# A change to a kernel

A Trainium2 kernel in Tile for eight cores. Each change is traced through the code before it is run; then its result is given, and at the end why.

## The inputs

From the reference program:

~~~python
kernel_name = 'mk_perceiver_d1_seqx_r4_8b0b00'
~~~

The reference program's inputs, by name, type and shape, before any split over the cores:

~~~text
x: bfloat16 [128, 32, 256]
ctx_1024: bfloat16 [128, 257, 256]
mask_BxSxS2_ff0: bfloat16 [128, 32, 257]
L0_xattn_Wq: bfloat16 [256, 256]
L0_xattn_bq: bfloat16 [256]
L0_xattn_Wk: bfloat16 [256, 256]
L0_xattn_bk: bfloat16 [256]
L0_xattn_Wv: bfloat16 [256, 256]
L0_xattn_bv: bfloat16 [256]
L0_xattn_Wo: bfloat16 [256, 256]
L0_xattn_bo: bfloat16 [256]
L0_attn_W_in: bfloat16 [784, 256]
L0_attn_conv_w: bfloat16 [768, 4]
L0_attn_conv_b: bfloat16 [768]
L0_attn_A_param: bfloat16 [16]
L0_attn_dt_bias: bfloat16 [16]
L0_attn_W_out: bfloat16 [256, 256]
L0_ffn_w_router: bfloat16 [8, 256]
L0_ffn_w_gate: bfloat16 [8, 256, 704]
L0_ffn_w_up: bfloat16 [8, 256, 704]
L0_ffn_w_down: bfloat16 [8, 704, 256]
~~~

## The kernel

This version passes the check below. Parts that the changes do not touch are left out, as marked.

~~~python
from concourse import mybir
import concourse.bass as bass
BF = mybir.dt.bfloat16
F32 = mybir.dt.float32
FR = mybir.dt.float32r
I32 = mybir.dt.int32
AF = mybir.ActivationFunctionType
ALU = mybir.AluOpType
AX = mybir.AxisListType
CORES = ("core_a", "core_b", "hbm")
NB = 16
S = 32
T = 257
D = 256
H = 16
E = 8
INTER = 704
DA = D + 24
def input_shard_spec():
    return {
        "x": (CORES, None, None),
        "ctx_1024": (CORES, None, None),
        "mask_BxSxS2_ff0": (CORES, None, None),
    }
def kernel(tc, ins, outs):
    nc = tc.nc
    ins = {k: v[tuple(slice(None) for _ in v.shape)] for k, v in ins.items()}
    out = outs[0][:, :, :]
    fast = False
    with tc.sbuf_pool(name="const", bufs=1) as cp, \
         tc.sbuf_pool(name="work", bufs=2) as wp:
        dp = tc.alloc_tile_pool(name="dram", bufs=1, space=bass.MemoryType.DRAM)
        pc_ = tc.alloc_tile_pool(name="pc", bufs=1, space=bass.MemoryType.PSUM)
        pa = tc.alloc_tile_pool(name="pa", bufs=3, space=bass.MemoryType.PSUM)
        ap_ = tc.alloc_tile_pool(name="att", bufs=1)
        qp = tc.alloc_tile_pool(name="qbs", bufs=1)
        su = tc.alloc_tile_pool(name="su", bufs=1, side="right")
        ps = tc.alloc_tile_pool(name="ps", bufs=2, space=bass.MemoryType.PSUM)
        po = tc.alloc_tile_pool(name="po", bufs=1, space=bass.MemoryType.PSUM)
        nc.scalar.preload_act_table_set("natural_log_exp_and_others")
        banks = {"a": (pa, "a"), "s": (ps, "s"), "o": (po, "o"), "c0": (pc_, "c0"), "c1": (pc_, "c1")}
        def PT(name, tag, dt=F32):
            pool, tg = banks[tag]
            return pool.tile([128, 512 if dt == F32 else 1024], dt, name=name, tag=tg)
        x_sb = su.tile([128, 4, D], BF, name="x_sb")
# ... lines 46 to 48 left out
        def load_w(k):
            wn[k] = su.tile([128, 2, D], BF, name="n_" + k)
            nc.sync.dma_start(out=wn[k][:], in_=ins[k].rearrange("(a p) c -> p a c", p=128))
        ctxs = {}
        msk = ap_.tile([128, 4, T], BF, name="msk")
        def load_ctx(b):
            ctxs[b] = ap_.tile([128, 2, D], BF, name="ctx", tag="ctx", bufs=6)
            nc.sync.dma_start(out=ctxs[b][:], in_=ins["ctx_1024"][b, 0:256, :].rearrange("(t p) c -> p t c", p=128))
        def load_mrep(b):
            m = wp.tile([128, T], BF, name="mrep", tag="mrep", bufs=1)
            for h in range(4):
                nc.sync.dma_start(out=m[32 * h:32 * h + 32, :], in_=ins["mask_BxSxS2_ff0"][b])
            return m
        bq_sb = cp.tile([128, 2], BF, name="bq_sb")
        bv_sb = cp.tile([128, 2], BF, name="bv_sb")
        bo_sb = cp.tile([128, 2], BF, name="bo_sb")
        ctxl = su.tile([16, D], BF, name="ctxl")
# ... lines 66 to 81 left out
        bo_rep = su.tile([128, D], BF, name="bo_rep")
# ... lines 83 to 85 left out
        win = su.tile([128, 6, D], BF, name="win")
        nc.sync.dma_start(out=win[:], in_=ins["L0_attn_W_in"][0:768, :].rearrange("(a p) c -> p a c", p=128))
        wdt = su.tile([16, D], BF, name="wdt")
        nc.sync.dma_start(out=wdt[:], in_=ins["L0_attn_W_in"][768:784, :])
        load_ctx(5)
        convw = cp.tile([128, 6, 4], BF, name="convw")
        convb = cp.tile([128, 6], BF, name="convb")
# ... lines 93 to 95 left out
        ap_rep = cp.tile([128, H], BF, name="ap_rep")
        dtb_rep = cp.tile([128, H], BF, name="dtb_rep")
        nc.sync.dma_start(out=ap_rep[:], in_=ins["L0_attn_A_param"].partition_broadcast(128))
        nc.sync.dma_start(out=dtb_rep[:], in_=ins["L0_attn_dt_bias"].partition_broadcast(128))
        wout = su.tile([128, 2, D], BF, name="wout")
        nc.sync.dma_start(out=wout[:], in_=ins["L0_attn_W_out"].rearrange("(a p) c -> p a c", p=128))
        wr = su.tile([8, D], BF, name="wr")
        nc.sync.dma_start(out=wr[:], in_=ins["L0_ffn_w_router"])
        wg = cp.tile([128, E, 2, INTER], BF, name="wg")
        wu = cp.tile([128, E, 2, INTER], BF, name="wu")
        wd = cp.tile([128, E, 6, D], BF, name="wd")
        def load_e(e):
            nc.sync.dma_start(out=wg[:, e, :, :], in_=ins["L0_ffn_w_gate"][e].rearrange("(a p) n -> p a n", p=128))
            nc.sync.dma_start(out=wu[:, e, :, :], in_=ins["L0_ffn_w_up"][e].rearrange("(a p) n -> p a n", p=128))
            nc.sync.dma_start(out=wd[:, e, 0:5, :], in_=ins["L0_ffn_w_down"][e, 0:640, :].rearrange("(a p) n -> p a n", p=128))
            nc.sync.dma_start(out=wd[64:128, e, 5, :], in_=ins["L0_ffn_w_down"][e, 640:704, :])
        ones_f = su.tile([128, 128], BF, name="ones_f")
        nc.gpsimd.memset(ones_f[:], 1.0)
        ident = cp.tile([128, 128], BF, name="ident")
        nc.gpsimd.affine_select(out=ident[:], in_=ones_f[:, 0:128], pattern=[[-1, 128]], compare_op=ALU.is_equal,
                                fill=0.0, base=0, channel_multiplier=1)
        ident32 = cp.tile([128, 128], F32, name="ident32")
        nc.gpsimd.affine_select(out=ident32[:], in_=ones_f[:], pattern=[[-1, 128]], compare_op=ALU.is_equal,
                                fill=0.0, base=0, channel_multiplier=1)
        zero_f = su.tile([128, 1], F32, name="zero_f")
        nc.gpsimd.memset(zero_f[:], 0.0)
        eps_c = cp.tile([128, 1], F32, name="eps_c")
        nc.gpsimd.memset(eps_c[:], 1e-5)
        ones_c = cp.tile([128, 1], F32, name="ones_c")
        nc.gpsimd.memset(ones_c[:], 1.0)
        sel8 = cp.tile([128, 2, 4], F32, name="sel8")
        sel8a = su.tile([128, 2, 4], F32, name="sel8a")
# ... lines 128 to 131 left out
        selh = cp.tile([128, 8], F32, name="selh")
        nc.gpsimd.tensor_copy(out=selh[:].rearrange("p (h g) -> p g h", g=2), in_=sel8[:])
        sel4 = cp.tile([128, 4, 8, S], BF, name="sel4")
        nc.gpsimd.affine_select(out=sel4[:], in_=ones_f[:, 0:1].unsqueeze(2).unsqueeze(3).to_broadcast([128, 4, 8, S]),
                                pattern=[[-S, 4], [0, 8], [-1, S]], compare_op=ALU.is_equal, fill=0.0, base=0, channel_multiplier=1)
        btri = cp.tile([128, 4, S], F32, name="btri")
        btria = su.tile([128, 4, S], F32, name="btria")
# ... lines 139 to 142 left out
        ones_b = cp.tile([128, 128], BF, name="ones_b")
        nc.gpsimd.memset(ones_b[:], 1.0)
        prev_b = cp.tile([128, 128], BF, name="prev_b")
        nc.gpsimd.affine_select(out=prev_b[:], in_=ones_b[:], pattern=[[1, 128]], compare_op=ALU.is_gt,
                                fill=0.0, base=0, channel_multiplier=-1)
        row0_i = wp.tile([128, 2, E], I32, name="row0_i", tag="row0_i", bufs=1)
        nc.gpsimd.iota(row0_i[:], pattern=[[0, 2], [128, E]], base=0, channel_multiplier=0)
        row0 = cp.tile([128, 2, E], F32, name="row0")
        nc.gpsimd.tensor_copy(out=row0[:], in_=row0_i[:])
        slot_i = wp.tile([128, 256], mybir.dt.int32, name="slot_i", tag="tl", bufs=1)
        nc.gpsimd.iota(slot_i[:], pattern=[[1, 256]], base=1, channel_multiplier=0)
        slot = cp.tile([128, 256], BF, name="slot")
        nc.gpsimd.tensor_copy(out=slot[:], in_=slot_i[:])
        utri = cp.tile([S, S], FR, name="utri")
        nc.gpsimd.affine_select(out=utri[:], in_=ones_f[0:S, 0:S], pattern=[[-1, S]], compare_op=ALU.is_gt,
                                fill=0.0, base=0, channel_multiplier=1)
        causal = cp.tile([S, S], F32, name="causal")
        nc.gpsimd.affine_select(out=causal[:], in_=ones_f[0:S, 0:S], pattern=[[1, S]], compare_op=ALU.is_ge,
                                fill=0.0, base=0, channel_multiplier=-1)
        later = cp.tile([S, S], FR, name="later")
        nc.gpsimd.tensor_scalar(out=later[:], in0=causal[:], scalar1=30000.0, scalar2=-30000.0, op0=ALU.mult, op1=ALU.add)
        vbuf = []
        for n in range(4):
            v = cp.tile([128, 2, 4, 65], BF, name="vbuf%d" % n)
            nc.gpsimd.memset(v[:, :, :, 64:65], 1.0)
            vbuf.append(v)
        def tpose(dst, srcs):
            n = len(srcs)
            k = srcs[0].shape[0]
            pt = PT("pt", dst or "a", BF)
            for j, s_ in enumerate(srcs):
                nc.tensor.transpose(pt[:, j * k:(j + 1) * k], s_, ident[0:k, 0:k])
            return pt[:, 0:n * k].rearrange("p (n k) -> p n k", n=n)
        def tpose_hl(hi, lo, src, pt=None, tag="a"):
            if pt is None:
                pt = PT("pt32", tag)
            for j in range(2):
                nc.tensor.transpose(pt[:, j * 128:(j + 1) * 128], src[:, j * 128:(j + 1) * 128], ident32[:])
            v = pt[:, 0:256].rearrange("p (n k) -> p n k", n=2)
            nc.scalar.copy(out=hi, in_=v)
            nc.vector.tensor_tensor(out=lo, in0=v, in1=hi, op=ALU.subtract)
        def tpose_f(dst, src, tag, eng=None):
            pt = PT("pt32", tag)
            for j in range(2):
                nc.tensor.transpose(pt[:, j * 128:(j + 1) * 128], src[:, j * 128:(j + 1) * 128], ident32[:])
            v = pt[:, 0:256].rearrange("p (n k) -> p n k", n=2)
            if eng is None:
                nc.scalar.copy(out=dst, in_=v)
            else:
                eng.tensor_copy(out=dst, in_=v)
        def wT(name, src, na, perm=False, tag="a", dt=BF, pool=None, act=False):
            t = (pool or cp).tile([128, 2, na * 128], dt, name=name)
            for j in range(2):
                pt = tpose(tag, [src[:, a, j * 128:(j + 1) * 128] for a in range(na)])
                cpy = nc.scalar.copy if act else nc.vector.tensor_copy
                if perm:
                    for a in range(na):
                        cpy(
                            out=t[:, j, a * 128:(a + 1) * 128].rearrange("p (g h d) -> p g h d", g=2, h=4),
                            in_=pt[:, a, :].rearrange("p (h g d) -> p g h d", g=2, h=4))
                else:
                    cpy(out=t[:, j, :].rearrange("p (n k) -> p n k", n=na), in_=pt)
            return t
        def ln_stats(mv, src):
            st = wp.tile([128, 6], F32, name="st", tag="ln_st", bufs=4)
            nc.vector.bn_stats(out=st[:], in_=src)
            nc.vector.bn_aggr(out=mv, in_=st[:])
        def ln_rstd(rs, mv, n):
            nc.scalar.activation(out=rs[:, 1, :], in_=mv[:, :, 1], func=AF.Ln, bias=eps_c[:])
            nc.scalar.activation(out=rs[:, 0, :], in_=rs[:, 1, :], func=AF.Exp, scale=-0.5)
        def ln_apply(dst, src, mv, rs):
            nc.vector.tensor_scalar(out=dst, in0=src, scalar1=mv[:, 0:1], scalar2=rs,
                                    op0=ALU.subtract, op1=ALU.mult)
        xmv = cp.tile([128, 4, 2], F32, name="xmv")
        xrs = cp.tile([128, 2, 4], F32, name="xrs")
        xhT = su.tile([128, 2, 4, 128], FR, name="xhT")
        bq4 = cp.tile([128, 2], F32, name="bq4")
        qs = ap_.tile([128, 2, 512], FR, name="qs")
        def norm_x(i, tag, eng):
            xh = wp.tile([128, D], F32, name="xh", tag="h2")
            ln_apply(xh[:], x_sb[:, i, :], xmv[:, i, :], xrs[:, 0, i:i + 1])
            tpose_f(xhT[:, :, i, :], xh, tag, eng)
        def proj_q(lo, hi, tag):
            c = slice(lo * 128, hi * 128)
            for j in range(2):
                pq = PT("pq", tag)
                for n in range(2):
                    nc.tensor.matmul(pq[:, 0:(hi - lo) * 128], lhsT=wqT[:, n, j * 128:(j + 1) * 128],
                                     rhs=xhT[:, n, lo:hi, :].rearrange("p a b -> p (a b)"), start=(n == 0), stop=(n == 1))
                if lo == 0:
                    nc.vector.tensor_scalar(out=qs[:, j, c], in0=pq[:, 0:(hi - lo) * 128], scalar1=0.25, scalar2=bq4[:, j:j + 1], op0=ALU.mult, op1=ALU.add)
                else:
                    nc.scalar.activation(out=qs[:, j, c], in_=pq[:, 0:(hi - lo) * 128], func=AF.Identity, scale=0.25, bias=bq4[:, j:j + 1])
# ... lines 236 to 243 left out
        def build_qb(i, again=None):
            if again:
                qbs[i] = qb = again.tile([128, 2, 4, 8, S], FR, name="qbf", tag="qbf")
            else:
                qbs[i] = qb = qp.tile([128, 2, 4, 8, S], FR, name="qb%d" % i)
# ... lines 249 to 258 left out
        ctxlT = su.tile([128, 2, 16], BF, name="ctxlT")
        klT = cp.tile([128, 2, 18], FR, name="klT")
        kls = ap_.tile([128, 2, 4, 4, 32], FR, name="kls")
# ... lines 262 to 292 left out
        vlr = ap_.tile([128, NB, 64], BF, name="vlr")
        mlast = ap_.tile([128, 4, 4], F32, name="mlast")
        dall = ap_.tile([128, 4, 16], F32, name="dall")
        wl = {}
        def late_setup():
# ... lines 298 to 302 left out
            vl4 = su.tile([16, 4, 64], BF, name="vl4")
            nc.vector.tensor_copy(out=vl4[:].rearrange("b h (g d) -> b g h d", g=4), in_=pv[0:16, 0:256].rearrange("b (g h d) -> b g h d", g=4, h=4))
            vld = dp.tile([4, 16, 64], BF, name="vld")
# ... lines 306 to 315 left out
            wf = su.tile([128, 2, 24], FR, name="wf")
# ... lines 317 to 320 left out
            ones_r = su.tile([128, 128], FR, name="ones_r")
# ... lines 322 to 325 left out
            wfc = su.tile([128, 2, 24], FR, name="wfc")
            wfh = su.tile([128, 2, 2, 24], BF, name="wfh")
# ... lines 328 to 332 left out
            def aug(name, src, m):
                t = cp.tile([128, 2, D + m], FR, name=name)
                for j in range(2):
                    pt = tpose("c1", [src[:, a, j * 128:(j + 1) * 128] for a in range(2)])
                    nc.vector.tensor_copy(out=t[:, j, 0:D].rearrange("p (n k) -> p n k", n=2), in_=pt)
                pa2 = PT("pa2", "c1")
                for j in range(2):
                    for n in range(4):
                        nc.tensor.matmul(pa2[:, j * m:(j + 1) * m], lhsT=src[:, n % 2, j * 128:(j + 1) * 128], rhs=wfh[:, n // 2, n % 2, 0:m],
                                         start=(n == 0), stop=(n == 3))
                nc.vector.tensor_copy(out=t[:, :, D:], in_=pa2[:, 0:2 * m].rearrange("p (j m) -> p j m", j=2))
                return t
            woA = aug("woA", wn["L0_xattn_Wo"], 24)
            wl["woA"] = woA
            bvf = su.tile([128, 4], FR, name="bvf")
# ... lines 348 to 353 left out
            bo_eff = su.tile([128, DA], F32, name="bo_eff")
# ... lines 355 to 368 left out
            std = su.tile([128, 4], F32, name="std")
# ... lines 370 to 374 left out
            winT = cp.tile([128, 2, 768], BF, name="winT")
# ... lines 376 to 384 left out
        def ctx_t(b):
            pt = tpose(None, [ctxs[b][:, t, j * 128:(j + 1) * 128] for j in range(2) for t in range(2)])
            cT = wp.tile([128, 2, 256], BF, name="cT", tag="cT")
            nc.vector.tensor_copy(out=cT[:].rearrange("p j (t k) -> p (j t) k", t=2), in_=pt)
            st_cT[b] = cT
        def proj_k(b):
            cT = st_cT[b]
            pk = PT("pk2", "a")
            for j in range(2):
                for k in range(2):
                    nc.tensor.matmul(pk[:, j * 256:(j + 1) * 256], lhsT=wkT[:, k, j * 128:(j + 1) * 128], rhs=cT[:, k, :],
                                     start=(k == 0), stop=(k == 1))
            kT = wp.tile([128, 2, 256], FR, name="kT", tag="kT")
            nc.scalar.copy(out=kT[:].rearrange("p j t -> p (j t)"), in_=pk[:])
            st_kT[b] = kT
        def proj_v(b):
            cT = st_cT.pop(b)
            pv = PT("pv2", "a")
            for t in range(2):
                for k in range(2):
                    nc.tensor.matmul(pv[:, t * 256:(t + 1) * 256], lhsT=cT[:, k, t * 128:(t + 1) * 128], rhs=wvT[:, k, :],
                                     start=(k == 0), stop=(k == 1))
            nc.scalar.copy(out=vbuf[b % 4][:, :, :, 0:64], in_=pv[:].rearrange("p (t g d) -> p t g d", t=2, g=4))
        def chunk_state(i):
            if i not in st_ch:
                st_ch[i] = (wp.tile([128, 4, 4], BF, name="pl", tag="pl"),
                            wp.tile([128, 2, 4, 2, 16], F32, name="orw", tag="orw"),
                            dall[:, i, :].rearrange("p (a b c) -> p a b c", a=2, b=4))
            return st_ch[i]
        def scores(b, g):
            i, bb, j = b // 4, b % 4, g // 2
            if g == 0:
                st_pr[b] = wp.tile([128, 4, T], BF, name="pr", tag="pr", bufs=1)
# ... lines 418 to 423 left out
            nm = wp.tile([128, 1], F32, name="nm", tag="nm", bufs=6)
            sm_ = wp.tile([128, T], F32, name="sm_", tag="sm_", bufs=1)
# ... lines 426 to 428 left out
        def probs_t(b, c):
            pr = st_pr[b]
            if c == 0:
                st_ptl[b] = wp.tile([128, 2, 4, 128], BF, name="ptl", tag="ptl", bufs=3)
            pt = tpose(None, [pr[:, 2 * c + n // 2, (n % 2) * 128:(n % 2) * 128 + 128] for n in range(4)])
            nc.scalar.copy(out=st_ptl[b][:, :, 2 * c:2 * c + 2, :].rearrange("p t g k -> p g t k"),
                           in_=pt.rearrange("p (g t) k -> p g t k", g=2))
        def last_keys(i, b0=0):
            pl = chunk_state(i)[0]
            sp = PT("spl", "s")
            for j in range(2):
                nc.tensor.matmul(sp[:, j * 128:(j + 1) * 128], lhsT=kls[:, j, i].rearrange("p a b -> p (a b)"),
                                 rhs=qs[:, j, i * 128:(i + 1) * 128], start=True, stop=True)
            tl = wp.tile([128, 2, 4, 32], F32, name="tl", tag="tl", bufs=1)
            nc.vector.transpose(out=tl[:].rearrange("p a b c -> p (a b c)"), in_=sp[:, 0:256])
            sl = wp.tile([128, 4, 2, 2], F32, name="sl", tag="sl")
            for bb in range(b0, 4):
                nc.vector.tensor_scalar(out=sl[:, bb], in0=tl[:, :, bb, 2 * bb:2 * bb + 2], scalar1=mlast[:, i, bb:bb + 1], scalar2=None, op0=ALU.add)
            nc.scalar.activation(out=pl[:, b0:, :], in_=sl[:, b0:].rearrange("p b j g -> p b (j g)"), func=AF.Exp)
        def pe_mask(b):
            return b < 4 or b >= 13
        def scores_t(b, t):
            i, bb = b // 4, b % 4
            if t == 0:
                st_ptl[b] = wp.tile([128, 2, 4, 128], BF, name="ptl", tag="ptl", bufs=3)
# ... lines 454 to 466 left out
        def exp_mask(i):
            st_em[i] = wp.tile([128, 2, 128], BF, name="em", tag="em")
            pt = tpose(None, [msk[:, i, t * 128:(t + 1) * 128] for t in range(2)])
            nc.scalar.activation(out=st_em[i][:], in_=pt, func=AF.Exp)
# ... lines 471 to 487 left out
        xb = cp.tile([128, 4, DA], F32, name="xb")
        x1 = cp.tile([128, 4, DA], F32, name="x1")
        x2 = x1
        y0T = cp.tile([128, 2, S], F32, name="y0T")
        identr = cp.tile([128, 128], FR, name="identr")
        nc.gpsimd.tensor_copy(out=identr[:], in_=ident32[:])
        def cb_(i):
            return "c0" if i % 2 == 0 else "c1"
        def chunk_end(i):
            pl, orw, dsum = st_ch[i]
            pvl = wp.tile([128, 2, 4, 2, 16], F32, name="pvl", tag="pvlw", bufs=1)
# ... lines 499 to 501 left out
            rd = wp.tile([128, 16], F32, name="rd", tag="rd")
# ... lines 503 to 505 left out
            on = wp.tile([128, 16, 16], FR, name="on", tag="on")
# ... lines 507 to 510 left out
            oT = wp.tile([128, 2, 4 * S], FR, name="oT", tag="oT", bufs=1)
# ... lines 512 to 520 left out
            if t == 0:
                st_mv[p] = wp.tile([128, 2, 2], F32, name="mv", tag="ln_mv")
            ln_stats(st_mv[p][:, t, :], x1[:, i, 0:D])
            yield
        st_mv, st_rn = {}, {}
        def pair_end(p):
            rs = wp.tile([128, 2, 2], F32, name="rs", tag="ln_rs")
            ln_rstd(rs, st_mv[p], 2)
            yield
            z = wp.tile([128, 4, 2, H], F32, name="z", tag="z")
            for t in range(2):
                nc.vector.scalar_tensor_tensor(out=z[:, 0, t, :], in0=x1[:, 2 * p + t, D + 8:DA], scalar=rs[:, 0, t:t + 1], in1=dtb_rep[:],
                                               op0=ALU.mult, op1=ALU.add)
            yield
            nc.scalar.activation(out=z[:, 1], in_=z[:, 0], func=AF.Abs)
            nc.scalar.activation(out=z[:, 2], in_=z[:, 1], func=AF.Exp, scale=-1.0)
            nc.scalar.activation(out=z[:, 3], in_=z[:, 2], func=AF.Ln, bias=1.0)
            yield
            nc.vector.scalar_tensor_tensor(out=z[:, 0], in0=z[:, 0], scalar=0.0, in1=z[:, 3], op0=ALU.max, op1=ALU.add)
            nc.vector.tensor_tensor(out=z[:, 1], in0=z[:, 0], in1=ap_rep[:].unsqueeze(1).to_broadcast([128, 2, H]), op=ALU.mult)
            yield
            pc = PT("pc", "c0")
            btf = btri[:].rearrange("p a b -> p (a b)")
            nc.tensor.matmul(pc[:, 0:32], lhsT=btf, rhs=z[:, 1].rearrange("p a b -> p (a b)"), start=True, stop=True)
            yield
            en = wp.tile([128, 2, 2, H], F32, name="en", tag="en")
            nc.scalar.activation(out=en[:, 0].rearrange("p a b -> p (a b)"), in_=pc[:, 0:32], func=AF.Exp, scale=-1.0)
            yield
            pc2 = PT("pc2", "c0")
            nc.tensor.matmul(pc2[:, 0:32], lhsT=btf, rhs=en[:, 0].rearrange("p a b -> p (a b)"), start=True, stop=True)
            yield
            nc.vector.reciprocal(out=en[:, 1].rearrange("p a b -> p (a b)"), in_=pc2[:, 0:32])
            st_rn[p] = wp.tile([128, 2, H, 16], FR, name="rnorm", tag="rn", bufs=1)
            for t in range(2):
                nc.vector.tensor_tensor(out=st_rn[p][:, t], in0=en[:, 0, t].unsqueeze(2).to_broadcast([128, H, 16]),
                                        in1=en[:, 1, t].unsqueeze(2).to_broadcast([128, H, 16]), op=ALU.mult)
            yield
        h2T0 = cp.tile([128, 2, 2, S], BF, name="h2T0")
        amat0 = cp.tile([S, H], F32, name="amat0")
        def first():
            pl, orw, dsum = st_ch[0]
            rd = wp.tile([128, 2, 2], F32, name="rd0", tag="rd0")
            nc.vector.tensor_tensor(out=rd[:], in0=dsum[:, :, 0, :], in1=pl[:, 0, :].rearrange("p (j g) -> p j g", j=2), op=ALU.add)
            nc.vector.reciprocal(out=rd[:], in_=rd[:])
            on = wp.tile([128, 2, 2, 16], FR, name="on0", tag="on0", bufs=1)
# ... lines 566 to 569 left out
            oT = wp.tile([128, 2, S], FR, name="oT0", tag="oT0", bufs=1)
# ... lines 571 to 577 left out
            xf = wp.tile([S, DA], F32, name="xf0", tag="xf0", bufs=1)
            nc.vector.tensor_tensor(out=xf[:], in0=pw[0:S, 0:DA], in1=xb[0:S, 0, :], op=ALU.add)
            st = wp.tile([S, 6], F32, name="st0", tag="st0")
            mv = wp.tile([S, 2], F32, name="mv0", tag="mv0")
            rs = wp.tile([S, 2], F32, name="rs0", tag="rs0")
# ... lines 583 to 598 left out
            z = wp.tile([S, 4, H], F32, name="z0", tag="z0", bufs=1)
# ... lines 600 to 610 left out
        def ssm():
            sp2 = tc.alloc_tile_pool(name="ssmp", bufs=1, side="right", reuse_waits="tile")
            y_all = sp2.tile([128, 8, 2 * S], F32, name="y_all")
            winT = wl["winT"]
            y_mine = sp2.tile([128, 2 * S], F32, name="y_mine")
            xp = sp2.tile([128, 6, S + 3], F32, name="xp")
            nc.gpsimd.memset(xp[:, :, 0:3], 0.0)
            al = sp2.tile([S, H, S], FR, name="al")
# ... lines 619 to 626 left out
            acc = sp2.tile([128, 6, S], F32, name="acc")
            tmp = sp2.tile([128, 6, S], F32, name="tmpc")
            cv = sp2.tile([128, 6, S], F32, name="cv")
            bv_ = sp2.tile([128, 2, S], FR, name="bv_")
# ... lines 631 to 644 left out
            cb = sp2.tile([128, 2, 8, S], FR, name="cb")
# ... lines 646 to 654 left out
            lm = sp2.tile([S, H, S], F32, name="lm")
# ... lines 656 to 661 left out
            xs = sp2.tile([S, D], F32, name="xs")
# ... lines 663 to 671 left out
            mm = sp2.tile([S, H, S], F32, name="mm")
# ... lines 673 to 678 left out
            ysb = sp2.tile([S, D], F32, name="ysb")
# ... lines 680 to 694 left out
        def pair_tail(p):
# ... lines 696 to 701 left out
            oyT = wp.tile([128, 2, 2, 4, S], FR, name="oyT", tag="oyT", bufs=1)
# ... lines 703 to 707 left out
            for t in range(2):
                pw = PT("pw2", "c0" if t else "c1")
                for n in range(2):
                    nc.tensor.matmul(pw[:, 0:D + 8], lhsT=oyT[:, t, n].rearrange("p b s -> p (b s)"), rhs=woutA[:, n, :], start=(n == 0), stop=(n == 1))
                nc.vector.tensor_tensor(out=x2[:, 2 * p + t, 0:D + 8], in0=pw[:, 0:D + 8], in1=x1[:, 2 * p + t, 0:D + 8], op=ALU.add)
            yield
        st_r = {}
        NG = [8, 4]
        rows = [(cp.tile([128, 2, 2], I32, name="idx%d" % hf), cp.tile([128, 2, 2], F32, name="g2%d" % hf)) for hf in range(2)]
        tab = [dp.tile([NG[hf] * 128, D], BF, name="tab%d" % hf) for hf in range(2)]
        rt = [(cp.tile([128, 2, D], BF, name="h3b%d" % hf), cp.tile([128, 2, 8], F32, name="gt%d" % hf),
               cp.tile([128, 2, 8], F32, name="posp%d" % hf)) for hf in range(2)]
        okc = wp.tile([128, 80], F32, name="okc", tag="okc", bufs=1)
        oks = wp.tile([128, 64], F32, name="oks", tag="oks", bufs=1)
        def router(hf):
            mv = wp.tile([128, 2, 2], F32, name="rmv", tag="rmv")
            rs = wp.tile([128, 2, 2], F32, name="rrs", tag="rrs")
            h3b, gt, posp = rt[hf]
            lg = wp.tile([128, 4, 2, 8], F32, name="lg", tag="lg")
            mx = wp.tile([128, 2, 8], F32, name="mx", tag="mx")
# ... lines 728 to 730 left out
            sel = wp.tile([128, 2, 8], BF, name="sel", tag="sel")
            nc.vector.tensor_tensor(out=sel[:], in0=lx, in1=mx[:, :, 1:2].to_broadcast([128, 2, 8]), op=ALU.is_ge)
            for t in range(2):
                ln_stats(mv[:, t, :], x2[:, 2 * hf + t, 0:D])
            yield
            pp = PT("ppos", "c0")
            nc.tensor.matmul(pp[:, 0:8], lhsT=prev_b[:], rhs=sel[:, 0, :], start=True, stop=True)
            nc.tensor.matmul(pp[:, 8:16], lhsT=prev_b[:], rhs=sel[:, 1, :], start=True, stop=False)
            nc.tensor.matmul(pp[:, 8:16], lhsT=ones_b[:], rhs=sel[:, 0, :], start=False, stop=True)
            nc.tensor.matmul(pp[:, 16:24], lhsT=ones_b[:], rhs=sel[:, 0, :], start=True, stop=False)
            nc.tensor.matmul(pp[:, 16:24], lhsT=ones_b[:], rhs=sel[:, 1, :], start=False, stop=True)
            ln_rstd(rs, mv, 2)
            nc.vector.tensor_tensor(out=lg[:, 1], in0=lx, in1=mx[:, :, 0:1].to_broadcast([128, 2, 8]), op=ALU.subtract)
            nc.vector.scalar_tensor_tensor(out=posp[:], in0=pp[:, 0:16].rearrange("p (t e) -> p t e", t=2), scalar=1.0, in1=sel[:],
                                           op0=ALU.add, op1=ALU.mult)
            yield
            for t in range(2):
                nc.vector.scalar_tensor_tensor(out=rs[:, 1, t:t + 1], in0=mv[:, t, 0:1], scalar=-1.0, in1=rs[:, 0, t:t + 1], op0=ALU.mult, op1=ALU.mult)
                nc.scalar.activation(out=h3b[:, t, :], in_=x2[:, 2 * hf + t, 0:D], func=AF.Identity, scale=rs[:, 0, t:t + 1], bias=rs[:, 1, t:t + 1])
            for t in range(2):
                nc.scalar.activation(out=lg[:, 2, t], in_=lg[:, 1, t], func=AF.Exp, scale=rs[:, 0, t:t + 1])
            yield
            nc.vector.tensor_tensor(out=lg[:, 3], in0=lg[:, 2], in1=sel[:], op=ALU.mult)
            nc.vector.tensor_reduce(out=mx[:, :, 2:3], in_=lg[:, 3], axis=AX.X, op=ALU.add)
            nc.vector.reciprocal(out=mx[:, :, 3:4], in_=mx[:, :, 2:3])
            nc.vector.tensor_tensor(out=gt[:], in0=lg[:, 3], in1=mx[:, :, 3:4].to_broadcast([128, 2, 8]), op=ALU.mult)
            nc.vector.tensor_scalar(out=okc[:, 64 + 8 * hf:72 + 8 * hf], in0=pp[:, 16:24], scalar1=128.5, scalar2=None, op0=ALU.is_lt)
            st_r[hf] = (h3b, gt, posp)
            yield
            ng = NG[hf]
            rv = wp.tile([128, 3, 2, 8], F32, name="rv", tag="rv")
            rsum = wp.tile([128, 3, 2], F32, name="rsum", tag="rsum")
            idx, g2 = rows[hf]
            nc.vector.scalar_tensor_tensor(out=rv[:, 0, :, 0:ng], in0=posp[:, :, 0:ng], scalar=128.5, in1=sel[:, :, 0:ng], op0=ALU.is_lt, op1=ALU.mult)
            nc.vector.tensor_tensor(out=rv[:, 1, :, 0:ng], in0=posp[:, :, 0:ng], in1=row0[:, :, 0:ng], op=ALU.add)
            nc.vector.tensor_tensor(out=rv[:, 1, :, 0:ng], in0=rv[:, 1, :, 0:ng], in1=rv[:, 0, :, 0:ng], op=ALU.mult)
            nc.vector.tensor_tensor(out=rv[:, 0, :, 0:ng], in0=rv[:, 0, :, 0:ng], in1=gt[:, :, 0:ng], op=ALU.mult)
            nc.vector.tensor_reduce(out=rsum[:, 0, :], in_=rv[:, 1, :, 0:ng], axis=AX.X, op=ALU.max)
            nc.vector.tensor_reduce(out=rsum[:, 1, :], in_=rv[:, 1, :, 0:ng], axis=AX.X, op=ALU.add)
            nc.vector.tensor_reduce(out=rsum[:, 2, :], in_=rv[:, 0, :, 0:ng], axis=AX.X, op=ALU.add)
            nc.vector.tensor_tensor(out=rsum[:, 1, :], in0=rsum[:, 1, :], in1=rsum[:, 0, :], op=ALU.subtract)
            yield
            nc.vector.tensor_tensor(out=rv[:, 2, :, 0:ng], in0=rv[:, 1, :, 0:ng], in1=rsum[:, 0, :].unsqueeze(2).to_broadcast([128, 2, ng]), op=ALU.is_equal)
            nc.vector.tensor_tensor(out=rv[:, 2, :, 0:ng], in0=rv[:, 2, :, 0:ng], in1=rv[:, 0, :, 0:ng], op=ALU.mult)
            nc.vector.tensor_reduce(out=g2[:, 0, :], in_=rv[:, 2, :, 0:ng], axis=AX.X, op=ALU.add)
            nc.vector.tensor_tensor(out=g2[:, 1, :], in0=rsum[:, 2, :], in1=g2[:, 0, :], op=ALU.subtract)
            nc.vector.tensor_scalar(out=rsum[:, 0:2, :], in0=rsum[:, 0:2, :], scalar1=1.0, scalar2=128.0 * ng, op0=ALU.max, op1=ALU.min)
            nc.vector.tensor_scalar(out=idx[:], in0=rsum[:, 0:2, :], scalar1=-1.0, scalar2=None, op0=ALU.add)
        def run_router(hf):
            while hf not in x2_done:
                yield
            yield from router(hf)
        live = [early(), late_setup()]
        ssm_done = [False]
        x2_done = set()
        live.append(run_router(0))
        def after(i):
            yield from chunk_end(i)
            if i % 2:
                yield from pair_end(i // 2)
                while not ssm_done[0]:
                    yield
                yield from pair_tail(i // 2)
                x2_done.add(i // 2)
        def advance():
            for g_ in list(live):
                if next(g_, "end") == "end":
                    live.remove(g_)
# ... lines 799 to 848 left out
        pa.release()
        while not ssm_done[0]:
            advance()
        pacc = tc.alloc_tile_pool(name="pacc", bufs=1, space=bass.MemoryType.PSUM, reuse_waits="tile")
        pm = tc.alloc_tile_pool(name="pm", bufs=5, space=bass.MemoryType.PSUM, reuse_waits="tile")
        mp = tc.alloc_tile_pool(name="moe", bufs=1, side="right", reuse_waits="tile")
        for k_ in "aso":
            banks[k_] = (pm, "m")
        def PM(name, dt=F32):
            return pm.tile([128, 512 if dt == F32 else 1024], dt, name=name, tag="m")
        def moe(hf, base, silu, ng=0, hook=None):
            h3b, gt, posp = st_r[hf]
            acc = pacc.tile([128, 2, 256], F32, name="yacc", tag="acc") if ng < E else None
            sl = slot[:, base:base + 128]
            xgs, ohTs, hts, accs = {}, {}, {}, acc
            def gather(p):
                oh = mp.tile([128, 2, 2, 128], BF, name="oh", tag="oh", bufs=2)
                for t in range(2):
                    for e2 in range(2):
                        e = 2 * p + e2
                        (nc.vector if silu else nc.gpsimd).tensor_scalar(out=oh[:, t, e2, :], in0=sl, scalar1=posp[:, t, e:e + 1], scalar2=None, op0=ALU.is_equal)
                px = PM("pxg")
                for k in range(2):
                    for t in range(2):
                        nc.tensor.matmul(px[:, k * 256:(k + 1) * 256], lhsT=h3b[:, t, k * 128:(k + 1) * 128],
                                         rhs=oh[:, t].rearrange("p a b -> p (a b)"), start=(t == 0), stop=(t == 1))
                xg = mp.tile([128, 2, 2, 128], BF, name="xg", tag="xg", bufs=2)
                nc.scalar.copy(out=xg[:].rearrange("p a b c -> p (a b c)"), in_=px[:])
                xgs[p] = xg
            def scatter(p):
                ow = mp.tile([128, 2, 2, 128], BF, name="ow", tag="ow", bufs=2)
                for t in range(2):
                    for e2 in range(2):
                        e = 2 * p + e2
                        (nc.vector if silu else nc.gpsimd).tensor_scalar(out=ow[:, t, e2, :], in0=sl, scalar1=posp[:, t, e:e + 1], scalar2=gt[:, t, e:e + 1],
                                                                         op0=ALU.is_equal, op1=ALU.mult)
                pt = PM("poh", BF)
                for e2 in range(2):
                    for t in range(2):
                        n = e2 * 2 + t
                        nc.tensor.transpose(pt[:, n * 128:(n + 1) * 128], ow[:, t, e2, :], ident[:])
                ohT = mp.tile([128, 2, 2, 128], BF, name="ohT", tag="ohT", bufs=2)
                nc.scalar.copy(out=ohT[:].rearrange("p a b c -> p (a b c)"), in_=pt[:, 0:512])
                ohTs[p] = ohT
            def ffn(e):
                xg = xgs[e // 2]
                ht = mp.tile([128, 6, 128], BF, name="ht", tag="ht", bufs=2)
                sg = mp.tile([128, 6, 128], F32 if not silu else BF, name="sg%d" % silu, tag="sg", bufs=2)
                hts[e] = ht
                def mm(dst, w, m):
                    c0 = m * 128 if m < 5 else INTER - 128
                    for k in range(2):
                        nc.tensor.matmul(dst, lhsT=w[:, e, k, c0:c0 + 128], rhs=xg[:, k, e % 2, :], start=(k == 0), stop=(k == 1))
                def act(m0, n, g, u):
                    sv = sg[:, m0:m0 + n, :].rearrange("p a b -> p (a b)")
                    hv = ht[:, m0:m0 + n, :].rearrange("p a b -> p (a b)")
                    if silu:
                        nc.scalar.activation(out=sv, in_=g, func=AF.Silu)
                        nc.vector.tensor_tensor(out=hv, in0=u, in1=sv, op=ALU.mult)
                    else:
                        nc.scalar.activation(out=sv, in_=g, func=AF.Tanh, scale=0.5)
                        nc.vector.scalar_tensor_tensor(out=sv, in0=sv, scalar=1.0, in1=g, op0=ALU.add, op1=ALU.mult)
                        nc.vector.tensor_tensor(out=hv, in0=u, in1=sv, op=ALU.mult)
# ... lines 912 to 914 left out
                for m in range(4):
                    mm(ua[:, m * 128:(m + 1) * 128], wu, m)
                act(0, 4, ga[:], ua[:])
                for m in range(2):
                    mm(gb[:, m * 128:(m + 1) * 128], wg, 4 + m)
                    mm(gb[:, 256 + m * 128:256 + (m + 1) * 128], wu, 4 + m)
                act(4, 2, gb[:, 0:256], gb[:, 256:512])
            def down(e):
                ht = hts.pop(e)
                py = PM("py")
                for m in range(6):
                    r0 = 0 if m < 5 else 64
                    nc.tensor.matmul(py[:, 0:256], lhsT=ht[r0:128, m, :], rhs=wd[r0:128, e, m, :], start=(m == 0), stop=(m == 5))
                y = mp.tile([128, 256], BF, name="y", tag="y", bufs=3)
                if silu:
                    nc.scalar.copy(out=y[:], in_=py[:, 0:256])
                else:
                    nc.scalar.mul(out=y[:], in_=py[:, 0:256], mul=0.5)
                if e < ng:
                    nc.sync.dma_start(out=tab[hf][e * 128:(e + 1) * 128, :], in_=y[:])
                    return
                for t in range(2):
                    nc.tensor.matmul(acc[:, t, :], lhsT=ohTs[e // 2][:, e % 2, t, :], rhs=y[:],
                                     start=(e == ng and t == 0), stop=(e == E - 1), skip_group_check=True)
            gather(0)
            for e in range(E + 1):
                if e < E:
                    if e % 2 == 0 and e + 2 < E:
                        gather(e // 2 + 1)
                    ffn(e)
                    if e % 2 == 0 and e >= ng:
                        scatter(e // 2)
                if e:
                    down(e - 1)
                if e == ng and ng:
                    fetch(hf)
                if hook and e == hook[0]:
                    hook[1]()
            return acc
        ygs = {}
        def fetch(hf):
            idx = rows[hf][0]
            ygs[hf] = {}
            for t in range(2):
                for k in range(2):
                    yg = mp.tile([128, D], BF, name="yg", tag="yg%d%d" % (t, k))
                    nc.gpsimd.indirect_dma_start(out=yg[:], out_offset=None, in_=tab[hf][:, :],
                                                 in_offset=bass.IndirectOffsetOnAxis(ap=idx[:, k, t:t + 1], axis=0))
                    ygs[hf][t, k] = yg
        def weigh(hf):
            g2 = rows[hf][1]
            for t in range(2):
                for k in range(2):
                    xv = x2[:, 2 * hf + t, 0:D]
                    nc.vector.scalar_tensor_tensor(out=xv, in0=ygs[hf][t, k][:], scalar=g2[:, k, t:t + 1], in1=xv, op0=ALU.mult, op1=ALU.add)
        def finish_half(hf, acc):
            mines = new_mine(hf)
            if hf == 0:
                weigh(0)
                nc.scalar.copy(out=mines[0][:, 0:2 * D].rearrange("p (t d) -> p t d", t=2), in_=x2[:, 0:2, 0:D])
                nc.vector.tensor_reduce(out=mines[0][:, 2 * D:].bitcast(F32), in_=okc[:], axis=AX.X, op=ALU.add)
                return mines
            for t in range(2):
                nc.vector.tensor_tensor(out=mines[t][:], in0=acc[:, t, :], in1=x2[:, 2 + t, 0:D], op=ALU.add)
            add_half(hf, acc)
            return mines
        def new_mine(hf):
            if hf == 0:
                return [mp.tile([128, 2 * D + 2], BF, name="mine", tag="mine0")]
            return [mp.tile([128, D], BF, name="mine", tag="mine1%d" % t) for t in range(2)]
        def add_half(hf, acc):
            for t in range(2):
                nc.vector.tensor_tensor(out=x2[:, 2 * hf + t, 0:D], in0=acc[:, t, :], in1=x2[:, 2 * hf + t, 0:D], op=ALU.add)
        def local_count(name, lo, hi):
            okr = wp.tile([128, 1], F32, name="okr" + name, tag="okr", bufs=1)
            nc.vector.tensor_reduce(out=okr[:], in_=okc[:, lo:hi], axis=AX.X, op=ALU.add)
            return load_count(okr, name, 128 * (hi - lo))
        def load_count(okr, name, most):
            pf = PT("pf" + name, "c0")
            nc.tensor.matmul(pf[0:1, 0:1], lhsT=okr[:], rhs=ones_c[:], start=True, stop=True)
            okf = wp.tile([1, 1], I32, name="okf" + name, tag="okf", bufs=1)
            nc.vector.tensor_copy(out=okf[:], in_=pf[0:1, 0:1])
            return nc.values_load(okf[0:1, 0:1], min_val=0, max_val=most,
                                  skip_runtime_bounds_check_because="a count of comparisons")
        of = out.flatten_outer_dims().rearrange("(r i p) d -> p r i d", r=8, p=128)
        def send(hf, mines):
            evs = [fp.tile([128, 8] + list(m.shape[1:]), BF, name="every", tag="every%d%d" % (hf, t)) for t, m in enumerate(mines)]
            with tc.collective(replica_groups=[list(range(8))], shared_outs=[v[:] for v in evs], sems=len(evs)) as cc:
                for v, m, sem in zip(evs, mines, cc.sems):
                    cc.remote_dma_broadcast_einops(v[:], m[:], remote_sem=sem, repeat="R p f -> S p R f")
                for v, sem in zip(evs, cc.sems):
                    cc.wait_inc(sem, 16, acquire=[v[:]])
            for t, v in enumerate(evs):
                if hf == 0:
                    for r in range(8):
                        nc.sync.dma_start(out=of[:, r, 0:2, :], in_=v[:, r, 0:2 * D].rearrange("p (i d) -> p i d", i=2))
                else:
                    for r in range(0, 8, 2):
                        nc.sync.dma_start(out=of[:, r:r + 2, 2 + t, :], in_=v[:, r:r + 2, :])
            return evs[0]
        df = dall[:].rearrange("p a b -> p (a b)")
        nc.vector.tensor_scalar(out=oks[:], in0=df, scalar1=1e-20, scalar2=None, op0=ALU.is_gt)
        nc.vector.scalar_tensor_tensor(out=okc[:, 0:64], in0=df, scalar=1e20, in1=oks[:], op0=ALU.is_lt, op1=ALU.mult)
        while 0 not in st_r:
            advance()
        live.append(run_router(1))
        while live:
            advance()
        qp.release()
        fp = tc.alloc_tile_pool(name="fin", bufs=1, reuse_waits="tile")
        moe(0, 0, False, ng=NG[0])
        evr = []
        acc1 = moe(1, 0, True, ng=NG[1], hook=(3, lambda: evr.append(send(0, finish_half(0, None)))))
        weigh(1)
        send(1, finish_half(1, acc1))
        every = evr[0]
        okr = wp.tile([128, 1], F32, name="okr", tag="okr", bufs=1)
        nc.vector.tensor_reduce(out=okr[:], in_=every[:, :, 2 * D:].bitcast(F32).rearrange("p a b -> p (a b)"), axis=AX.X, op=ALU.add)
        ok = load_count(okr, "a", 81920)
        with tc.If(ok < 81920, preferred_fallthrough_block=False):
          okd = local_count("d", 0, 64)
          with tc.If(okd < 8192):
            for i in range(4):
                st_ch.pop(i, None)
                build_qb(i, fp)
                for b in range(4 * i, 4 * i + 4):
# ... lines 1041 to 1081 left out
~~~

## The check

Each version is built for the chip and then run in the instruction-level simulator with its race detector on. The run must end, and the outputs must be finite and agree with the reference within bounds. A version can fail by a data race, a semaphore race, a deadlock, NaN or inf, wrong values, a read of memory that it has not written, or a refusal by the build. The simulator fills memory that was never written with NaN and refuses most reads of bytes that still belong to an earlier tile. Tile gives a tile its slot at its first write; tiles of one tag take their slots in the order in which the code first writes them, while other ready work may be reordered; a deadlock over slots is found when the kernel is built.

## Change 1, to the kernel above

~~~diff
--- before.py
+++ after.py
@@ -121,6 +121,8 @@
         nc.gpsimd.memset(zero_f[:], 0.0)
         eps_c = cp.tile([128, 1], F32, name="eps_c")
         nc.gpsimd.memset(eps_c[:], 1e-5)
+        mhalf = cp.tile([128, 2], F32, name="mhalf")
+        nc.gpsimd.memset(mhalf[:], -0.5)
         ones_c = cp.tile([128, 1], F32, name="ones_c")
         nc.gpsimd.memset(ones_c[:], 1.0)
         sel8 = cp.tile([128, 2, 4], F32, name="sel8")
@@ -210,6 +212,9 @@
         def ln_rstd(rs, mv, n):
             nc.scalar.activation(out=rs[:, 1, :], in_=mv[:, :, 1], func=AF.Ln, bias=eps_c[:])
             nc.scalar.activation(out=rs[:, 0, :], in_=rs[:, 1, :], func=AF.Exp, scale=-0.5)
+        def pow_rstd(rs, mv):
+            nc.gpsimd.tensor_scalar(out=rs[:, 1, :], in0=mv[:, :, 1], scalar1=1e-5, scalar2=None, op0=ALU.add)
+            nc.gpsimd.tensor_tensor(out=rs[:, 0, :], in0=rs[:, 1, :], in1=mhalf[:], op=ALU.pow)
         def ln_apply(dst, src, mv, rs):
             nc.vector.tensor_scalar(out=dst, in0=src, scalar1=mv[:, 0:1], scalar2=rs,
                                     op0=ALU.subtract, op1=ALU.mult)
@@ -525,7 +530,10 @@
         st_mv, st_rn = {}, {}
         def pair_end(p):
             rs = wp.tile([128, 2, 2], F32, name="rs", tag="ln_rs")
-            ln_rstd(rs, st_mv[p], 2)
+            if p:
+                pow_rstd(rs, st_mv[p])
+            else:
+                ln_rstd(rs, st_mv[p], 2)
             yield
             z = wp.tile([128, 4, 2, H], F32, name="z", tag="z")
             for t in range(2):
@@ -712,6 +720,7 @@
                 nc.vector.tensor_tensor(out=x2[:, 2 * p + t, 0:D + 8], in0=pw[:, 0:D + 8], in1=x1[:, 2 * p + t, 0:D + 8], op=ALU.add)
             yield
         st_r = {}
+        sels, oh0 = {}, {}
         NG = [8, 4]
         rows = [(cp.tile([128, 2, 2], I32, name="idx%d" % hf), cp.tile([128, 2, 2], F32, name="g2%d" % hf)) for hf in range(2)]
         tab = [dp.tile([NG[hf] * 128, D], BF, name="tab%d" % hf) for hf in range(2)]
@@ -739,10 +748,18 @@
             nc.tensor.matmul(pp[:, 8:16], lhsT=ones_b[:], rhs=sel[:, 0, :], start=False, stop=True)
             nc.tensor.matmul(pp[:, 16:24], lhsT=ones_b[:], rhs=sel[:, 0, :], start=True, stop=False)
             nc.tensor.matmul(pp[:, 16:24], lhsT=ones_b[:], rhs=sel[:, 1, :], start=False, stop=True)
-            ln_rstd(rs, mv, 2)
+            if hf:
+                pow_rstd(rs, mv)
+            else:
+                ln_rstd(rs, mv, 2)
             nc.vector.tensor_tensor(out=lg[:, 1], in0=lx, in1=mx[:, :, 0:1].to_broadcast([128, 2, 8]), op=ALU.subtract)
             nc.vector.scalar_tensor_tensor(out=posp[:], in0=pp[:, 0:16].rearrange("p (t e) -> p t e", t=2), scalar=1.0, in1=sel[:],
                                            op0=ALU.add, op1=ALU.mult)
+            if hf == 0 and not oh0:
+                oh0[0] = ap_.tile([128, 2, 2, 128], BF, name="oh0", tag="ctx", bufs=6)
+                for t in range(2):
+                    for e2 in range(2):
+                        nc.vector.tensor_scalar(out=oh0[0][:, t, e2, :], in0=slot[:, 0:128], scalar1=posp[:, t, e2:e2 + 1], scalar2=None, op0=ALU.is_equal)
             yield
             for t in range(2):
                 nc.vector.scalar_tensor_tensor(out=rs[:, 1, t:t + 1], in0=mv[:, t, 0:1], scalar=-1.0, in1=rs[:, 0, t:t + 1], op0=ALU.mult, op1=ALU.mult)
@@ -755,8 +772,11 @@
             nc.vector.reciprocal(out=mx[:, :, 3:4], in_=mx[:, :, 2:3])
             nc.vector.tensor_tensor(out=gt[:], in0=lg[:, 3], in1=mx[:, :, 3:4].to_broadcast([128, 2, 8]), op=ALU.mult)
             nc.vector.tensor_scalar(out=okc[:, 64 + 8 * hf:72 + 8 * hf], in0=pp[:, 16:24], scalar1=128.5, scalar2=None, op0=ALU.is_lt)
+            sels[hf] = sel
             st_r[hf] = (h3b, gt, posp)
-            yield
+        def rows_of(hf):
+            gt, posp = rt[hf][1:]
+            sel = sels[hf]
             ng = NG[hf]
             rv = wp.tile([128, 3, 2, 8], F32, name="rv", tag="rv")
             rsum = wp.tile([128, 3, 2], F32, name="rsum", tag="rsum")
@@ -769,7 +789,6 @@
             nc.vector.tensor_reduce(out=rsum[:, 1, :], in_=rv[:, 1, :, 0:ng], axis=AX.X, op=ALU.add)
             nc.vector.tensor_reduce(out=rsum[:, 2, :], in_=rv[:, 0, :, 0:ng], axis=AX.X, op=ALU.add)
             nc.vector.tensor_tensor(out=rsum[:, 1, :], in0=rsum[:, 1, :], in1=rsum[:, 0, :], op=ALU.subtract)
-            yield
             nc.vector.tensor_tensor(out=rv[:, 2, :, 0:ng], in0=rv[:, 1, :, 0:ng], in1=rsum[:, 0, :].unsqueeze(2).to_broadcast([128, 2, ng]), op=ALU.is_equal)
             nc.vector.tensor_tensor(out=rv[:, 2, :, 0:ng], in0=rv[:, 2, :, 0:ng], in1=rv[:, 0, :, 0:ng], op=ALU.mult)
             nc.vector.tensor_reduce(out=g2[:, 0, :], in_=rv[:, 2, :, 0:ng], axis=AX.X, op=ALU.add)
@@ -862,8 +881,9 @@
             sl = slot[:, base:base + 128]
             xgs, ohTs, hts, accs = {}, {}, {}, acc
             def gather(p):
-                oh = mp.tile([128, 2, 2, 128], BF, name="oh", tag="oh", bufs=2)
-                for t in range(2):
+                first_ = ng and hf == 0 and p == 0
+                oh = oh0[0] if first_ else mp.tile([128, 2, 2, 128], BF, name="oh", tag="oh", bufs=2)
+                for t in range(0 if first_ else 2):
                     for e2 in range(2):
                         e = 2 * p + e2
                         (nc.vector if silu else nc.gpsimd).tensor_scalar(out=oh[:, t, e2, :], in0=sl, scalar1=posp[:, t, e:e + 1], scalar2=None, op0=ALU.is_equal)
@@ -915,10 +935,12 @@
                 for m in range(4):
                     mm(ua[:, m * 128:(m + 1) * 128], wu, m)
                 act(0, 4, ga[:], ua[:])
+                advance()
                 for m in range(2):
                     mm(gb[:, m * 128:(m + 1) * 128], wg, 4 + m)
                     mm(gb[:, 256 + m * 128:256 + (m + 1) * 128], wu, 4 + m)
                 act(4, 2, gb[:, 0:256], gb[:, 256:512])
+                advance()
             def down(e):
                 ht = hts.pop(e)
                 py = PM("py")
@@ -946,6 +968,9 @@
                         scatter(e // 2)
                 if e:
                     down(e - 1)
+                    advance()
+                if e == 2 and ng:
+                    rows_of(hf)
                 if e == ng and ng:
                     fetch(hf)
                 if hook and e == hook[0]:
@@ -1018,11 +1043,11 @@
         while 0 not in st_r:
             advance()
         live.append(run_router(1))
+        moe(0, 0, False, ng=NG[0])
         while live:
             advance()
         qp.release()
         fp = tc.alloc_tile_pool(name="fin", bufs=1, reuse_waits="tile")
-        moe(0, 0, False, ng=NG[0])
         evr = []
         acc1 = moe(1, 0, True, ng=NG[1], hook=(3, lambda: evr.append(send(0, finish_half(0, None)))))
         weigh(1)
~~~

### Trace

1. The diff in order.
 - `mhalf`, [128, 2] F32 in `cp`, set to -0.5 on GpSimd.
 - `pow_rstd`: two GpSimd instructions on `rs` and `mv`.
 - `pair_end(1)` and `router(1)` use it; index 0 keeps `ln_rstd`.
 - New dicts `sels`, `oh0`.
 - `router(0)` writes `oh0[0]`, [128, 2, 2, 128] BF, from `ap_` under tag "ctx" (bufs=6).
 - The end of `router` becomes `rows_of(hf)`; two yields go.
 - `gather(0)` of `moe(0, ng=8)` reads `oh0[0]`.
 - `ffn` gains two `advance()` calls and the expert loop one; `rows_of(hf)` runs at e == 2.
 - `moe(0, ...)` moves above `while live` and `qp.release()`.

2. Operands of `pow_rstd`. `mv[:, :, 1]`, `rs[:, 1, :]`, `rs[:, 0, :]` and `mhalf[:]` are all [128, 2] F32 in SBUF, with no PSUM operand. Both `mv` tiles are [128, 2, 2], filled by `ln_stats` for t = 0 and 1. The base is a variance plus 1e-5, so it is positive, and power -0.5 is finite and equals exp(-0.5 ln(v + eps)). Does GpSimd accept `ALU.pow` between two tensors? The Trainium skill does not say; no printed line rules it out. This stays as a residual risk.

3. The two instructions are neighbours on GpSimd, the second reading what the first wrote. The Trainium skill's GPSIMD page warns that consecutive Pool instructions do not order different Q7 cores. Here both cover partitions 0-127 with the same mapping, so core k reads only its own 16 partitions, and Tile also tracks the dependency. In `router(1)` the next stage overwrites `rs[:, 1, t:t+1]` on VectorE: a write after a read on the same tracked tile, so it waits. The `mhalf` memset precedes every generator.

4. Does `oh0` fit the "ctx" slot? 2·2·128·2 = 1024 bytes; a ctx tile is 2·256·2 = 1024 bytes. The tag does not grow. `mhalf` adds 8 bytes before padding, too little to total against unseen lines.

5. Can `oh0` deadlock over the six slots? Its first write is after `pair_tail(0)`, which waits for `ssm_done`. If a ctx tile still occupies a slot, its reader is `ctx_t`, a TensorE transpose of loaded data. That transpose needs nothing from the router's one-hot. `oh0` itself is read by the four `px` matmuls of `gather(0)` and then releases. Later users of the tag could only be the fallback's loads, traced afterwards. No cycle appears from the printed lines. `ap_` is alive, since `dall` of the same pool is read immediately before the wait for `st_r`.

6. Contents of `oh0`. In `moe(0, 0, ...)`, `sl = slot[:, 0:128]` and p = 0 gives e = e2. The router writes `oh0[0][:, t, e2, :]` with `posp[:, t, e2:e2 + 1]`, for all four (t, e2), after `posp` is written. `range(0 if first_ else 2)` skips rewriting. With ng = 0, `first_` is 0, so a fresh `oh` is built. For hf = 1, `first_` is False. At p = 1, 2, 3, `oh` comes from `mp`. All bytes read are written.

7. Does `rows_of` see live data? `sels[0]` is the `wp` tile of tag "sel" with bufs 2. `router(1)` takes the other slot during `moe(0)`, even if it gets there before e == 2. `gt` and `posp` are per-half tiles in `cp`. In `moe(0)` the loop order is: e = 2, `down(1)`, `advance()`, `rows_of(0)`; at e = 8, `down(7)`, then `fetch(0)` reads `idx0`. In `moe(1)`: e = 2 `rows_of(1)`, e = 3 hook, e = 4 `fetch(1)`. `weigh(0)` in the hook reads `g20`, written long before. The fallback's `moe` with ng left at 0 calls neither. A third "sel" tile is only possible in the fallback, after both `rows_of` calls.

8. Is `router(1)` complete before its consumers? `while live: advance()` still precedes `moe(1, ...)`, so `st_r[1]`, `h3b`, `gt` and okc[:, 72:80] exist. `finish_half(0)` reduces all 80 columns of `okc` inside `moe(1)`: 64 from `dall`, 8 from each router. The `dall` comparison is still traced before `moe(0)`; that text did not move.

9. Reentrancy: is `moe` called inside a generator that `advance()` would resume? `moe(0)` is called at kernel level. During `moe(1)` and afterwards `live` is empty, so `advance()` does nothing. None falls inside the collective block.

10. PSUM. `pm` has 5 banks, `pacc` 1, c0 and c1 2: eight. `moe(0)` has ng = 8, so `acc` is None. Live generators may now run between the "m" tiles of an expert. First trip: px(0), px(1), ga, ua; `advance()`; gb; `advance()`. Middle trip, e = 2: px, ga, ua, `advance()`, gb, `advance()`, py, `advance()`. Between one `advance()` and the next at most px, ga and ua are first written, so one or two live tiles held over a yield still leave five slots enough. At the last trip, e = 8, only py is taken. Can gb's first write stand behind a live tile whose reader is traced later than the slot's reuse? That reader would be one `advance()` away, within the five-slot ring. Whether unseen generator lines hold three such tiles is not shown. Two live tiles never share a bank, so interleaving clears no other group's bits.

11. Banks c0/c1. `ppos` is held over two yields in c0, a bank that `pair_end` and `pair_tail` use too. Generators advance in the same relative order as before, and `moe(0)` uses neither bank, so the sequence of c0 first writes is unaltered. `run_router(1)` starts only after `x2_done` holds 1, when pair 1's c0 work is traced. `load_count` comes later.

12. Pools and x2. `mp` was opened before `qp.release()` in both versions and already coexists with `qp`; `fp` is opened before its first use in `send`. `moe(0)` does not write `x2`; pair 1's tail writes x2[:, 2:4], while `weigh(0)` touches x2[:, 0:2]. The DRAM table `tab[0]` is written in `down` and read in `fetch(0)` through tracked tiles, unchanged.

13. ScalarE now mixes Tanh with pair 1's Ln and Exp. The Trainium skill's ScalarE page states the compiler back end loads the needed table before each activation, so this costs time and leaves values right.

14. Weighing: no certain fault was found. The riskiest new access is `gather(0)` reading `oh0[0]` out of the shared "ctx" tag. It is closed by the four writes after `posp` in `router(0)`, equal sizes and an independent `ctx_t` reader. What remains is acceptance of the GpSimd power and slot pressure in unseen generators. The forecast is a pass.

Verdict before the run: it passes the check (chance of passing: 77 in 100).

### Result

The version passed the check.

## Why change 1 passed

A near version deadlocked:

~~~text
concourse.bass_interp.DeadlockException: Deadlock detected!
Tile tl_1550 (needed by I-1551, InstStreamTranspose from kernel.py::443) is waiting for a slot of tag 'tl' (without tag= or offset=, a tile's tag is its name) of pool 'work' (bufs=1); all of that tag's slots are held by oh0_1502.
Tile oh_2017 (needed by I-2018, InstTensorScalarPtr from kernel.py::878) is waiting for a slot of tag 'oh' (without tag= or offset=, a tile's tag is its name) of pool 'moe' (bufs=2); all of that tag's slots are held by oh_1807, oh_1899.
If the tiles on a line above must be live at the same time, raise bufs= for their tag or give some of them another tag.
[cut]
~~~

From that version to this one (the hunks that bear on the fault; 6 others are left out):

~~~diff
--- before.py
+++ after.py
@@ -741,10 +749,13 @@
             nc.tensor.matmul(pp[:, 16:24], lhsT=ones_b[:], rhs=sel[:, 0, :], start=True, stop=False)
             nc.tensor.matmul(pp[:, 16:24], lhsT=ones_b[:], rhs=sel[:, 1, :], start=False, stop=True)
-            ln_rstd(rs, mv, 2)
+            if hf:
+                pow_rstd(rs, mv)
+            else:
+                ln_rstd(rs, mv, 2)
             nc.vector.tensor_tensor(out=lg[:, 1], in0=lx, in1=mx[:, :, 0:1].to_broadcast([128, 2, 8]), op=ALU.subtract)
             nc.vector.scalar_tensor_tensor(out=posp[:], in0=pp[:, 0:16].rearrange("p (t e) -> p t e", t=2), scalar=1.0, in1=sel[:],
                                            op0=ALU.add, op1=ALU.mult)
             if hf == 0 and not oh0:
-                oh0[0] = wp.tile([128, 2, 2, 128], BF, name="oh0", tag="tl", bufs=1)
+                oh0[0] = ap_.tile([128, 2, 2, 128], BF, name="oh0", tag="ctx", bufs=6)
                 for t in range(2):
                     for e2 in range(2):
~~~

The likeliest break is the slot for `oh0`. `router(0)` writes it early, but its only reader is the `px` matmuls of `gather(0)`, traced much later. In between, `last_keys` takes tag "tl", which has `bufs=1`.

The near version put `oh0` under "tl". Its message says that `tl_1550` waits for a slot held by `oh0_1502`. `moe` also stops: `oh_2017` waits on `oh_1807` and `oh_1899`, by the printed loop the one-hots of p = 1 and 2.

The closing link is cut from the message, but is likely this. The stuck transpose keeps the score bank `spl` live. `pm` has 5 banks that reuse released PSUM (`pc_` 2 + `pacc` 1 + `pm` 5 = 8); the `px` of `gather(0)` has not run, so `oh0` is not released, but what holds `px` is not shown.

The rule comes from the message: a tile keeps its slot until its readers run, so a long-lived tile cannot take the only slot of a tag needed meanwhile by work that its own readers depend on.

`tag="ctx", bufs=6` removes that edge. The size matches (1024 bytes each), and one held slot leaves five for any remaining context load. In the kernel before the change, no printed line puts a long-lived tile in "tl". Moving `moe(0)` above `while live` would not by itself free "tl"; that combination was not run.

On a chip. No chip run of this version is shown, and a pass in the simulator leaves that open.

The trace in hindsight. The forecast was right. Step 5 decided it, but closed on a guess: "Later users of the tag could only be the fallback's loads". The main loop is left out, and the near message shows a `last_keys` transpose (`tl_1550`) after `oh0_1502`, so main-path work does follow `oh0`. None of that work takes a slot of "ctx", so the guess holds; five slots remain besides, which the step omits.

Step 10 is false: "at most px, ga and ua are first written". At e = 0 it is four: px(0), px(1), ga, ua. Its conclusion about live tiles rests on left-out generator lines.

The pass settles that the build accepts GpSimd `ALU.pow` between tensors (step 2) and that this `advance()` interleaving finds slots (step 10), in the build and simulator only.

To carry over. When a tile written early and read late borrows another tag, list every tile of that tag first written in between and check that the slots left over can serve them; with `bufs=1` one such tile is enough to block, and its own reader may depend on what it blocks.
